# A change to a kernel

A Trainium2 kernel in Tile. Each change is traced through the code before it is run; then its result is given, and at the end why.

## The inputs

From the reference program:

~~~python
kernel_name = 'mk_conv_seq_d4_conv_nhwc64_106bd7'
~~~

The reference program's inputs, by name, type and shape:

~~~text
x: float32 [4, 64, 64, 64]
L0_conv_Wq: float32 [64, 64]
L0_conv_bq: float32 [64]
L0_conv_Wk: float32 [64, 64]
L0_conv_bk: float32 [64]
L0_conv_Wv: float32 [64, 64]
L0_conv_bv: float32 [64]
L0_conv_gamma: float32 [1]
L1_conv_ln1_g: float32 [64]
L1_conv_ln1_b: float32 [64]
L1_conv_pw1_w: float32 [64, 256]
L1_conv_pw1_b: float32 [256]
L1_conv_dw_w: float32 [3, 3, 1, 256]
L1_conv_dw_b: float32 [256]
L1_conv_sca_w: float32 [128, 128]
L1_conv_sca_b: float32 [128]
L1_conv_pw2_w: float32 [128, 64]
L1_conv_pw2_b: float32 [64]
L1_conv_beta: float32 [1, 1, 1, 64]
L1_conv_ln2_g: float32 [64]
L1_conv_ln2_b: float32 [64]
L1_conv_pw3_w: float32 [64, 256]
L1_conv_pw3_b: float32 [256]
L1_conv_pw4_w: float32 [128, 64]
L1_conv_pw4_b: float32 [64]
L1_conv_gamma: float32 [1, 1, 1, 64]
L3_conv_g_W: float32 [64, 32]
L3_conv_g_b: float32 [32]
L3_conv_phi_W: float32 [64, 32]
L3_conv_phi_b: float32 [32]
L3_conv_theta_W: float32 [64, 32]
L3_conv_theta_b: float32 [32]
L3_conv_w_W: float32 [32, 64]
L3_conv_w_b: float32 [64]
L3_conv_gamma: float32 [64]
L3_conv_beta: float32 [64]
~~~

## The kernel

This version passes the check below. Parts that the changes do not touch are left out, as marked.

~~~python
from contextlib import ExitStack
import concourse.bass as bass
import concourse.tile as tile
from concourse import mybir
from concourse.masks import make_identity
from concourse._compat import with_exitstack
F32 = mybir.dt.float32
AF = mybir.ActivationFunctionType
ALU = mybir.AluOpType
AX = mybir.AxisListType
PSUM = bass.MemoryType.PSUM
@with_exitstack
def general_path(ctx: ExitStack, tc: tile.TileContext, a: dict, out: bass.AP):
    nc = tc.nc
    B, H, W, C = a["x"].shape
    N = H * W
    assert (B, H, W, C) == (4, 64, 64, 64)
    EPS1, EPS3 = 1e-6, 1e-3
    const = ctx.enter_context(tc.tile_pool(name="const", bufs=1))
    keep = ctx.enter_context(tc.tile_pool(name="keep", bufs=1))
    big = ctx.enter_context(tc.tile_pool(name="big", bufs=3))
    xp = ctx.enter_context(tc.tile_pool(name="xp", bufs=3))
    wk = ctx.enter_context(tc.tile_pool(name="wk", bufs=8))
    vp = ctx.enter_context(tc.tile_pool(name="vp", bufs=1))
    sm = ctx.enter_context(tc.tile_pool(name="sm", bufs=3))
    pp = ctx.enter_context(tc.tile_pool(name="pp", bufs=2, space=PSUM))
    pa = ctx.enter_context(tc.tile_pool(name="pa", bufs=2, space=PSUM))
    def new_ps():
        return pp.tile([128, 1024], F32, tag="ps", name="ps")
    def new_acc():
        return pa.tile([128, 1024], F32, tag="acc", name="acc")
    def new_wk():
        return wk.tile([128, 1024], F32, tag="wk", name="wk")
    def new_big():
        return big.tile([128, 66 * 66], F32, tag="big", name="big")
    def new_x():
        return xp.tile([128, 32 * 65], F32, tag="x", name="x")[:, 0:2048]
    def new_xp():
        t = xp.tile([128, 32 * 65], F32, tag="x", name="x")
        return t.rearrange("p (w h) -> p w h", h=65)
    mm = nc.tensor.matmul
    act = nc.scalar.activation
    stt = nc.vector.scalar_tensor_tensor
    xr = keep.tile([128, 2, N], F32, name="xr")
    wy = keep.tile([128, 2, W, C], F32, name="wy")
# ... lines 46 to 50 left out
    ident = const.tile([128, 128], F32, name="ident")
    make_identity(nc, ident)
    jmat = const.tile([128, 128], F32, name="jmat")
# ... lines 54 to 56 left out
    cmat = const.tile([128, 128], F32, name="cmat")
    nc.vector.tensor_sub(cmat, ident, jmat)
    bnmat = const.tile([128, 128], F32, name="bnmat")
    nc.gpsimd.memset(bnmat, 1.0 / (B * N))
    ones = const.tile([128, 64], F32, name="ones")
    nc.gpsimd.memset(ones, 1.0)
    eps1 = const.tile([128, 1], F32, name="eps1")
    nc.gpsimd.memset(eps1, EPS1)
    eps3 = const.tile([128, 1], F32, name="eps3")
# ... lines 66 to 72 left out
    col, n_rows = {}, 0
    flat = {}
    for nm in names64 + names32 + names128:
# ... lines 76 to 81 left out
        col[nm] = n_rows
        n_rows += v.shape[0] // 128 if nm in names128 else 1
    rows = const.tile([n_rows, 128], F32, name="rows")
    nc.gpsimd.memset(rows, 0.0)
    for nm in names128:
# ... lines 87 to 90 left out
    for nm in names64 + names32:
# ... lines 92 to 97 left out
    vec = const.tile([128, n_rows], F32, name="vec")
    ps = new_ps()
# ... lines 100 to 104 left out
    def V(nm, i=0, lo=0, hi=128):
        k = col[nm] + i
        return vec[lo:hi, k : k + 1]
    gam0 = const.tile([128, 1], F32, name="gam0")
# ... lines 109 to 111 left out
    def bcast_rows(nm):
        n = a[nm].shape[0]
        t = const.tile([128, n], F32, name="bc_" + nm)
        nc.gpsimd.dma_start(
            out=t, in_=a[nm].rearrange("(o n) -> o n", o=1).to_broadcast([128, n])
        )
        return t
    bv = bcast_rows("L0_conv_bv")
# ... lines 120 to 123 left out
    def load2(nm):
        n = a[nm].shape[1]
        t = const.tile([128, n], F32, name="w_" + nm)
        for d in range(2):
            nc.gpsimd.dma_start(out=t[64 * d : 64 * d + 64, :], in_=a[nm])
        return t
    wv = load2("L0_conv_Wv")
    pw1 = load2("L1_conv_pw1_w")
    pw3 = load2("L1_conv_pw3_w")
    gw = load2("L3_conv_g_W")
    def doubled(nm):
        n = a[nm].shape[1]
        t = const.tile([128, 2, 64], F32, name="d_" + nm)
        if n < 64:
            nc.gpsimd.memset(t, 0.0)
        for d in range(2):
            for e in range(2):
                nc.gpsimd.dma_start(out=t[64 * d : 64 * d + 64, e, 0:n], in_=a[nm])
        return t.rearrange("p e n -> p (e n)")
    wq = doubled("L0_conv_Wq")
# ... lines 144 to 146 left out
    sca = const.tile([128, 128], F32, name="sca")
    nc.gpsimd.dma_start(out=sca, in_=a["L1_conv_sca_w"])
    pw2 = const.tile([128, C], F32, name="pw2")
    nc.gpsimd.dma_start(out=pw2, in_=a["L1_conv_pw2_w"])
    pw4 = const.tile([128, C], F32, name="pw4")
    nc.gpsimd.dma_start(out=pw4, in_=a["L1_conv_pw4_w"])
    www = const.tile([128, 65], F32, name="www")
# ... lines 154 to 157 left out
    diag = const.tile([128, 9, 128], F32, name="diag")
    for k in range(9):
        nc.vector.tensor_scalar_mul(diag[:, k, :], ident, V("L1_conv_dw_w", 2 * k))
    pwb = const.tile([128, 2, 2], F32, name="pwb")
    for i, (w_, sh, bi) in enumerate(
        ((pw1, "L1_conv_ln1_b", "L1_conv_pw1_b"), (pw3, "L1_conv_ln2_b", "L1_conv_pw3_b"))
    ):
        ps = new_ps()
# ... lines 166 to 168 left out
    resb = const.tile([128, 2], F32, name="resb")
    nc.vector.tensor_mul(resb[:, 0:1], V("L1_conv_pw2_b"), V("L1_conv_beta"))
    nc.vector.tensor_mul(resb[:, 1:2], V("L1_conv_pw4_b"), V("L1_conv_gamma"))
    def load_x(bp):
        xs = [new_x(), new_x()]
        for g in range(4):
            ps = new_ps()
            for i in range(8):
                nc.tensor.transpose(
                    ps[:, bass.ts(i, 128)], xr[:, bp, bass.ts(8 * g + i, 128)], ident
                )
            v = ps.rearrange("p (i b h) -> p i b h", i=8, b=2)
            for i, copy in enumerate((nc.vector.tensor_copy, nc.scalar.copy)):
                dst = xs[i][:, bass.ts(g, 512)].rearrange("p (i h) -> p i h", h=H)
                copy(dst, v[:, :, i, :])
        return xs
    def tok(x, s, j):
        if len(x.shape) == 3:
            return x[64 * s : 64 * s + 64, bass.ts(j, 8), 0:64]
        return x[64 * s : 64 * s + 64, bass.ts(j, 512)]
    def layer0(x):
# ... lines 190 to 196 left out
                nc.vector.tensor_scalar_add(q[:, cols], ps[:, 0:512], V("L0_conv_bq"))
                act(k[:, cols], ps[:, 512:1024], AF.Identity, bias=V("L0_conv_bk"))
        v = vp.tile([128, 32, C], F32, tag="v", name="v")
# ... lines 200 to 215 left out
        before = None
        for t in range(33):
            now = None
            if t < 32:
                e = [new_wk() for _ in range(4)]
                nmx = sm.tile([128, 4], F32, tag="nmx", name="nmx")
                sums = sm.tile([128, 4], F32, tag="sums", name="sums")
                vq = sm.tile([128, 4, C], F32, tag="vq", name="vq")
# ... lines 224 to 248 left out
            if now:
                nm = sm.tile([128, 1], F32, tag="nm", name="nm")
                nc.vector.tensor_reduce(nm, nmx, AX.X, ALU.min)
                wr = sm.tile([128, 4], F32, tag="wr", name="wr")
                act(wr, nmx, AF.Exp, bias=nm, scale=-1.0)
                tot = sm.tile([128, 1], F32, tag="tot", name="tot")
                prod = sm.tile([128, 4], F32, tag="prod", name="prod")
                stt(prod, sums, 1.0, wr, ALU.mult, ALU.mult, accum_out=tot)
                rec = sm.tile([128, 1], F32, tag="rec", name="rec")
# ... lines 258 to 288 left out
    def layer1(x):
# ... lines 290 to 316 left out
        ysum = sm.tile([128, 4], F32, tag="ysum", name="ysum")
# ... lines 318 to 347 left out
        ytot = sm.tile([128, 1], F32, tag="ytot", name="ytot")
        nc.vector.tensor_reduce(ytot, ysum, AX.X, ALU.add)
        ps = new_ps()
        mm(ps[:, 0:1], sca, ytot, start=True, stop=True)
        ch = sm.tile([128, 1], F32, tag="ch", name="ch")
        nc.vector.tensor_scalar(ch, ps[:, 0:1], 1.0 / N, V("L1_conv_sca_b"), ALU.mult, ALU.add)
        pw2s = sm.tile([128, C], F32, tag="pw2s", name="pw2s")
# ... lines 355 to 397 left out
    def neg_max(nmr, lhs, rhs, chunks):
        mx = sm.tile([128, 8, 4], F32, tag="mx", name="mx")
# ... lines 400 to 405 left out
        nm = sm.tile([128, 8], F32, tag="nm8", name="nm8")
        nc.vector.tensor_reduce(nm, mx, AX.X, ALU.max, negate=True)
        ps = new_ps()
        nc.tensor.transpose(ps[0:8, 0:128], nm, ident)
        nc.vector.tensor_copy(nmr, ps[0:8, 0:128])
    def layer2(x, b):
# ... lines 412 to 421 left out
        def maxima(ib):
            nmr = sm.tile([8, 128], F32, tag="nmr", name="nmr")
            neg_max(
                nmr,
                lambda r, ic: ko[0:64, bass.ts(ic, 128)],
                lambda r, jc: ko[0:64, bass.ts(jc, 512)],
                range(8 * ib, 8 * ib + 8),
            )
            nc.sync.dma_start(
                out=qm[64:65, bass.ts(ib, 1024)].rearrange("o (t n) -> o t n", t=8), in_=nmr
            )
# ... lines 433 to 480 left out
    def layer3(b):
# ... lines 482 to 502 left out
        gx = vp.tile([128, 32, 33], F32, tag="gx", name="gx")
# ... lines 504 to 519 left out
        def maxima(nb):
            nmr = sm.tile([8, 128], F32, tag="nmr", name="nmr")
# ... lines 522 to 534 left out
        for nb in range(4):
# ... lines 536 to 570 left out
            for r in range(2):
# ... lines 572 to 576 left out
                rec = sm.tile([128, 8], F32, tag="rec8", name="rec8")[p0 : p0 + 64, :]
# ... lines 578 to 584 left out
    xs = None
# ... lines 586 to 592 left out
    def channel_mean(src):
        ps = new_ps()
        for bp in range(2):
            part = sm.tile([128, C], F32, tag="part", name="part")
            nc.vector.tensor_reduce(part, src(bp).rearrange("p w c -> p c w"), AX.X, ALU.add)
            mm(ps[:, 0:C], bnmat, part, start=bp == 0, stop=bp == 1)
        return ps[:, 0:C]
    mean = const.tile([128, C], F32, name="mean")
    nc.vector.tensor_copy(mean, channel_mean(lambda bp: wy[:, bp]))
    def squares(bp):
        nc.vector.tensor_sub(wy[:, bp], wy[:, bp], mean.unsqueeze(1).to_broadcast([128, W, C]))
        t = new_big()[:, 0:N].rearrange("p (w c) -> p w c", c=C)
        act(t, wy[:, bp], AF.Square)
        return t
    scale = const.tile([128, C], F32, name="scale")
    act(scale, channel_mean(squares), AF.Sqrt, bias=eps3)
# ... lines 609 to 621 left out
LO, HI = 1e-26, 1e26
@with_exitstack
def fast_path(ctx: ExitStack, tc: tile.TileContext, a: dict, out: bass.AP, bad):
    nc = tc.nc
    B, H, W, C = a["x"].shape
    N = H * W
    assert (B, H, W, C) == (4, 64, 64, 64)
    EPS1, EPS3 = 1e-6, 1e-3
    const = ctx.enter_context(tc.tile_pool(name="const", bufs=1))
    keep = ctx.enter_context(tc.tile_pool(name="keep", bufs=1))
    big = ctx.enter_context(tc.tile_pool(name="big", bufs=5))
    ep = ctx.enter_context(tc.tile_pool(name="ep", bufs=6))
    tp = ctx.enter_context(tc.tile_pool(name="tp", bufs=2))
    xn = ctx.enter_context(tc.tile_pool(name="xn", bufs=1))
    sm = ctx.enter_context(tc.tile_pool(name="sm", bufs=2))
    pp = ctx.enter_context(tc.tile_pool(name="pp", bufs=3, space=PSUM))
    pa = ctx.enter_context(tc.tile_pool(name="pa", bufs=2, space=PSUM))
    PW = 65
    def new_ps(name="ps"):
        return pp.tile([128, 1024], F32, tag="ps", name=name)
    def new_acc(name="acc"):
        return pa.tile([128, 512], F32, tag="acc", name=name)
    def new_e(name="e"):
        return ep.tile([128, 2048], F32, tag="e", name=name)
    def new_t(name="t"):
        return tp.tile([128, 1024], F32, tag="t", name=name)
    def new_big(name):
        return big.tile([128, 4096], F32, tag="big", name=name)
    def new_pad(name="pad"):
        return big.tile([128, 66 * PW + 2], F32, tag="pad", name=name, bufs=1)
    mm = nc.tensor.matmul
    act = nc.scalar.activation
    stt = nc.vector.scalar_tensor_tensor
    X = keep.tile([128, B, 2048], F32, name="X")
    by_rows = "h (q p w) c -> p h q (w c)"
    rows_x = []
    for b in range(B):
        if b % 2 == 0:
            both = new_big("xr")
        t = both[:, bass.ts(b % 2, 2048)].rearrange("p (q n) -> p q n", n=128)
        src = a["x"][b].rearrange(by_rows, p=2, w=2)
        for g in range(2):
            for p in range(2):
                nc.sync.dma_start(
# ... lines 666 to 668 left out
    ident = const.tile([128, 128], F32, name="ident")
    make_identity(nc, ident)
    cmat = const.tile([128, 128], F32, name="cmat")
    nc.gpsimd.memset(cmat, 0.0)
    sel = new_t("sel")[:, 0:128]
    nc.gpsimd.memset(sel, 0.0)
    for s in range(2):
        nc.gpsimd.memset(cmat[64 * s : 64 * s + 64, 64 * s : 64 * s + 64], -1.0 / C)
        nc.gpsimd.memset(sel[64 * s : 64 * s + 64, s:128:32], 1.0)
    nc.vector.tensor_add(cmat, cmat, ident)
    jsel = const.tile([128, 32], F32, name="jsel")
    nc.vector.tensor_scalar_mul(jsel, sel[:, 0:32], 1.0 / C)
    bsel = const.tile([128, 128], F32, name="bsel")
    ps = new_ps()
    nc.tensor.transpose(ps[:, 0:128], sel, ident)
    nc.vector.tensor_copy(bsel, ps[:, 0:128])
    eps1 = const.tile([128, 1], F32, name="eps1")
    nc.gpsimd.memset(eps1, EPS1)
    eps3 = const.tile([128, 1], F32, name="eps3")
    nc.gpsimd.memset(eps3, EPS3)
    ones = const.tile([128, 64], F32, name="ones")
    nc.gpsimd.memset(ones, 1.0)
    def blocks(nm, weight, n_out, places, width):
        t = const.tile([128, width], F32, name=nm)
        nc.gpsimd.memset(t, 0.0)
        for s, o in places:
            nc.gpsimd.dma_start(out=t[64 * s : 64 * s + 64, o : o + n_out], in_=a[weight])
        return t
    wq = blocks("wq", "L0_conv_Wq", 64, [(s, 64 * e) for s in range(2) for e in range(2)], 128)
    wk = blocks("wk", "L0_conv_Wk", 64, [(0, 0), (1, 64)], 128)
    wv = blocks("wv", "L0_conv_Wv", 64, [(0, 0), (1, 64)], 128)
    names64 = [
        "L0_conv_bq", "L0_conv_bk", "L1_conv_ln1_g", "L1_conv_ln1_b", "L1_conv_pw2_b", "L1_conv_beta",
        "L1_conv_ln2_g", "L1_conv_ln2_b", "L1_conv_pw4_b", "L1_conv_gamma",
        "L3_conv_w_b", "L3_conv_gamma", "L3_conv_beta",
    ]
    names32 = ["L3_conv_theta_b", "L3_conv_phi_b"]
    names128 = ["L1_conv_pw1_b", "L1_conv_dw_b", "L1_conv_pw3_b", "L1_conv_sca_b", "L1_conv_dw_w"]
    col, n_rows = {}, 0
    flat = {}
    for nm in names64 + names32 + names128:
        v = a[nm]
        if len(v.shape) == 4:
            v = v.rearrange("x y z c -> (x y z c)")
        flat[nm] = v
        col[nm] = n_rows
        n_rows += v.shape[0] // 128 if nm in names128 else 1
    rows = new_t("rows")[0:n_rows, 0:128]
    for nm in names128:
        r = flat[nm].shape[0] // 128
        nc.scalar.dma_start(
            out=rows[col[nm] : col[nm] + r, :], in_=flat[nm].rearrange("(r c) -> r c", r=r)
        )
    for nm in names64 + names32:
        n = flat[nm].shape[0]
        nc.scalar.dma_start(
            out=rows[col[nm] : col[nm] + 1, :].rearrange("o (d n) -> o d n", n=n),
            in_=flat[nm].rearrange("(r d n) -> r d n", r=1, d=1).to_broadcast([1, 128 // n, n]),
        )
    vec = const.tile([128, n_rows], F32, name="vec")
    ps = new_ps()
    nc.tensor.transpose(ps[:, :n_rows], rows, ident[:n_rows, :n_rows])
    nc.vector.tensor_copy(vec, ps[:, :n_rows])
    def V(nm, i=0, lo=0, hi=128):
        k = col[nm] + i
        return vec[lo:hi, k : k + 1]
    gam0 = const.tile([128, 1], F32, name="gam0")
    nc.scalar.dma_start(
        out=gam0, in_=a["L0_conv_gamma"].rearrange("(o n) -> o n", o=1).to_broadcast([128, 1])
    )
    def bcast_rows(nm):
        n = a[nm].shape[0]
        t = const.tile([128, n], F32, name="bc_" + nm)
        nc.gpsimd.dma_start(
            out=t, in_=a[nm].rearrange("(o n) -> o n", o=1).to_broadcast([128, n])
        )
        return t
    bv = bcast_rows("L0_conv_bv")
    gb = bcast_rows("L3_conv_g_b")
    pw1 = blocks("pw1", "L1_conv_pw1_w", 256, [(0, 0), (1, 0)], 256)
    sca = const.tile([128, 128], F32, name="sca")
    nc.gpsimd.dma_start(out=sca, in_=a["L1_conv_sca_w"])
    pw2 = const.tile([128, C], F32, name="pw2")
    nc.gpsimd.dma_start(out=pw2, in_=a["L1_conv_pw2_w"])
    pw3 = blocks("pw3", "L1_conv_pw3_w", 256, [(0, 0), (1, 0)], 256)
    pw4 = const.tile([128, C], F32, name="pw4")
    nc.gpsimd.dma_start(out=pw4, in_=a["L1_conv_pw4_w"])
    thw = [
        blocks(f"thw{jj}", "L3_conv_theta_W", 32, [(s, 64 * s + 32 * jj) for s in range(2)], 128)
        for jj in range(2)
    ]
    phw = blocks("phw", "L3_conv_phi_W", 32, [(s, 32 * k) for s in range(2) for k in range(4)], 128)
    gw = blocks("gw", "L3_conv_g_W", 32, [(0, 0), (1, 32)], 64)
    wo = []
    for jj in range(2):
        t = const.tile([128, 128], F32, name=f"wo{jj}")
# ... lines 765 to 769 left out
    pwb = const.tile([128, 2, 2], F32, name="pwb")
    for i, (w_, sh, bi) in enumerate(
        ((pw1, "L1_conv_ln1_b", "L1_conv_pw1_b"), (pw3, "L1_conv_ln2_b", "L1_conv_pw3_b"))
    ):
        ps = new_ps()
        for r in range(2):
            mm(ps[:, r : r + 1], w_[0:64, bass.ts(r, 128)], V(sh, 0, 0, 64), start=True, stop=True)
        nc.vector.tensor_add(pwb[:, i, :], ps[:, 0:2], vec[:, col[bi] : col[bi] + 2])
    resb = const.tile([128, 2], F32, name="resb")
    nc.vector.tensor_mul(resb[:, 0:1], V("L1_conv_pw2_b"), V("L1_conv_beta"))
    nc.vector.tensor_mul(resb[:, 1:2], V("L1_conv_pw4_b"), V("L1_conv_gamma"))
    sums0 = const.tile([128, B, 32], F32, name="sums0")
    sums2 = const.tile([128, B, 32], F32, name="sums2")
    ext3 = const.tile([128, B, 2, 2], F32, name="ext3")
    bst = const.tile([128, B, 2, 2, 6], F32, name="bst")
    def load_x(b):
        for g in range(2):
            ps = new_ps()
            for i in range(8):
                nc.tensor.transpose(ps[:, bass.ts(i, 128)], rows_x[b][:, 8 * g + i, :], ident)
            (nc.vector.tensor_copy if g else nc.scalar.copy)(X[:, b, bass.ts(g, 1024)], ps)
            yield 3.0
    def tok(x, s, j):
        return x[64 * s : 64 * s + 64, bass.ts(j, 512)]
    items, due = [], {}
    def at(i, fn):
        due.setdefault(i, []).append(fn)
    class Lane:
        def __init__(self):
            self.now, self.next, self.gens = 0.0, 0.0, []
        def add(self, *gens):
            if not self.gens:
                self.next = self.now
            self.gens += gens
        def step(self):
            try:
                self.next = max(self.next, self.now - 8.0) + next(self.gens[0])
            except StopIteration:
                self.gens.pop(0)
        def tick(self, us):
            self.now += us
            while self.gens and self.next <= self.now:
                self.step()
        def drain(self):
            while self.gens:
                self.step()
    conv, misc = Lane(), Lane()
    class Image:
        pass
    im = [Image() for _ in range(B)]
    def project0(b):
        x, m = X[:, b], im[b]
        m.q, kv = new_big("q"), new_big("kv")
        m.k = kv[:, 0:2048]
        m.v = kv[:, 2048:4096].rearrange("p (t c) -> p t c", c=C)
        for j in range(4):
            ps = new_ps()
            for s in range(2):
                mm(
                    ps[:, bass.ts(s, 512)], wq[64 * s : 64 * s + 64, :], tok(x, s, j),
                    start=True, stop=True,
                )
            nc.vector.tensor_scalar_add(
                m.q[:, 0:N].rearrange("p (s n) -> p s n", s=2)[:, :, bass.ts(j, 512)],
                ps.rearrange("p (s n) -> p s n", s=2),
                V("L0_conv_bq"),
            )
            yield 3.0
        for j in range(2):
            ps = new_ps()
            for i in range(2):
                mm(ps[:, bass.ts(i, 512)], wk, x[:, bass.ts(2 * j + i, 512)], start=True, stop=True)
            act(m.k[:, bass.ts(j, 1024)], ps, AF.Identity, bias=V("L0_conv_bk"))
            yield 3.0
        for j in range(2):
            ps = new_ps()
            for i in range(8):
                mm(ps[:, bass.ts(i, 128)], x[:, bass.ts(8 * j + i, 128)], wv, start=True, stop=True)
            for s in range(2):
                nc.vector.tensor_add(
                    m.v[:, 16 * s + 8 * j : 16 * s + 8 * j + 8, :],
                    ps.rearrange("p (t s c) -> p t s c", s=2, c=C)[:, :, s, :],
                    bv.unsqueeze(1).to_broadcast([128, 8, C]),
                )
            yield 3.0
    def layer0(b):
        x, m, first = X[:, b], im[b], len(items)
        tiles = {}
        def scores(t):
            es = [new_e() for _ in range(2)]
            zs = sm.tile([128, 4], F32, tag="zs", name="zs", bufs=4)
            vq = sm.tile([128, C], F32, tag="vq", name="vq", bufs=4)
            for g in range(4):
                ps = new_ps()
                for r in range(2):
                    rows_ = slice(64 * r, 64 * r + 64)
                    mm(
                        ps[:, bass.ts(r, 512)], m.q[rows_, bass.ts(t, 128)],
                        m.k[rows_, bass.ts(g, 512)], start=True, stop=True,
                    )
                act(
                    es[g // 2][:, bass.ts(g % 2, 1024)], ps, AF.Exp, bias=SHIFT0,
                    accum_out=zs[:, g : g + 1],
                )
            tiles[t] = es, vq, zs
        def scale(t):
            es, vq, zs = tiles[t]
            tot = sums0[:, b, t : t + 1]
            nc.vector.tensor_reduce(tot, zs, AX.X, ALU.add)
            rec = sm.tile([128, 1], F32, tag="rec", name="rec")
            nc.vector.reciprocal(rec, tot)
            nc.vector.tensor_scalar_mul(vq, m.v[:, t, :], rec)
        def products(p, half):
            accs = [new_acc() for _ in range(2)]
            for t in (2 * p, 2 * p + 1):
                es, vq, _ = tiles[t]
                for g in range(2):
                    for r in range(2):
                        mm(
                            accs[g][64 * r : 64 * r + 64, :], vq,
                            es[half][:, 1024 * g + 512 * r : 1024 * g + 512 * r + 512],
                            start=t == 2 * p, stop=t == 2 * p + 1,
                        )
            for g in range(2):
                xs = x[:, bass.ts(2 * half + g, 512)]
                stt(xs, accs[g], gam0, xs, ALU.mult, ALU.add)
        for t in range(32):
            items.append((lambda t=t: scores(t), 3.6))
        for p in range(16):
            for half in range(2):
                at(first + 2 * p + 2 + half, lambda p=p, half=half: products(p, half))
        for t in range(32):
            at(first + t, lambda t=t: scale(t))
    def norm(x, g, y):
        var = None
        for jp in range(2):
            ps = new_ps()
            for i in range(2):
                mm(ps[:, bass.ts(i, 512)], cmat, x[:, bass.ts(2 * jp + i, 512)], start=True, stop=True)
            t = new_t()
            act(t, ps, AF.Square)
            nc.vector.tensor_copy(y[:, bass.ts(jp, 1024)], ps)
            yield 7.0
            if var is None:
                var = new_ps("var")
            for i in range(2):
                p = 32 * (2 * jp + i)
                mm(var[p : p + 32, 0:512], jsel, t[:, bass.ts(i, 512)], start=True, stop=True)
        t = new_t()
        act(t[:, 0:512], var[:, 0:512], AF.Sqrt, bias=eps1)
        nc.vector.reciprocal(t[:, 512:1024], t[:, 0:512])
        yield 10.0
# ... lines 922 to 932 left out
    def layer1(b):
        x = X[:, b]
        y = xn.tile([128, 2048], F32, tag="xn", name="xn")
        yield from norm(x, V("L1_conv_ln1_g"), y)
        yg = new_big("yg")[:, 0:N].rearrange("p (w h) -> p w h", h=H)
        ysum = sm.tile([128, 4], F32, tag="ysum", name="ysum")
# ... lines 939 to 976 left out
        ytot = sm.tile([128, 1], F32, tag="ytot", name="ytot")
        nc.vector.tensor_reduce(ytot, ysum, AX.X, ALU.add)
        yield 3.5
        ps = new_ps()
        mm(ps[:, 0:1], sca, ytot, start=True, stop=True)
        ch = sm.tile([128, 1], F32, tag="ch", name="ch")
        nc.vector.tensor_scalar(ch, ps[:, 0:1], 1.0 / N, V("L1_conv_sca_b"), ALU.mult, ALU.add)
        pw2s = sm.tile([128, C], F32, tag="pw2s", name="pw2s")
# ... lines 985 to 999 left out
        z = xn.tile([128, 2048], F32, tag="xn", name="xn")
# ... lines 1001 to 1021 left out
    def features2(b):
        x = X[:, b]
        im[b].ko = ko = new_big("ko")
        kv = ko[:, 0:N].rearrange("p (a e n) -> p a e n", e=2, n=128)
        for g in range(2):
            ps = new_ps()
            for i in range(8):
                nc.tensor.transpose(ps[:, bass.ts(i, 128)], x[:, bass.ts(8 * g + i, 128)], ident)
            for e in range(2):
                src = ps[64 * e : 64 * e + 64, :].rearrange("p (a n) -> p a n", n=128)
                for d, copy in enumerate((nc.vector.tensor_copy, nc.scalar.copy)):
                    copy(kv[64 * d : 64 * d + 64, bass.ts(g, 8), e, :], src)
            yield 7.0
    def layer2(b):
        x, m, first = X[:, b], im[b], len(items)
        xw = x.rearrange("p (w h) -> p w h", h=H)
        m.ph = None
        m.zs = sm.tile([128, 32, 4], F32, tag="zs2", name="zs2")
        es, acc = {}, {}
        quads = ((0, 0), (1, 0), (0, 1), (1, 1))
        def scores(n):
            ib = n // 8
            for jb in range(4 * (n % 8), 4 * (n % 8) + 4):
                ps = new_ps()
                for r, c in quads:
                    rows_ = slice(64 * r, 64 * r + 64)
                    mm(
                        ps[64 * c : 64 * c + 64, bass.ts(r, 512)],
                        m.ko[rows_, 128 * jb + 64 * c : 128 * jb + 64 * c + 64],
                        m.ko[rows_, bass.ts(2 * ib + r, 512)], start=True, stop=True,
                    )
                if jb % 2 == 0:
                    e = new_e()
                es[n, jb] = e[:, bass.ts(jb % 2, 1024)]
                act(es[n, jb], ps, AF.Exp, bias=SHIFT2, accum_out=m.zs[:, jb, ib : ib + 1])
# ... lines 1057 to 1072 left out
        def turn(ib):
            ps = new_ps()
            for i in range(4):
                nc.tensor.transpose(
                    ps[:, bass.ts(i, 128)], m.ph[:, 2048 + 128 * i : 2176 + 128 * i], ident
                )
            nc.vector.tensor_copy(
                m.ph[:, bass.ts(ib, 512)].rearrange("p (r q h) -> p q r h", r=2, q=4),
                ps[:, 0:512].rearrange("p (q r h) -> p q r h", q=4, r=2),
            )
# ... lines 1083 to 1087 left out
    def close2(b):
        x, m = X[:, b], im[b]
        nc.vector.tensor_reduce(sums2[:, b, :], m.zs, AX.X, ALU.add)
        rz = sm.tile([128, 32], F32, tag="rz2", name="rz2")
        nc.vector.reciprocal(rz, sums2[:, b, :])
        for i in range(4):
            d = m.ph[:, bass.ts(i, 512)].rearrange("p (w h) -> p w h", h=H)
            nc.vector.tensor_mul(d, d, rz[:, bass.ts(i, 8)].unsqueeze(2).to_broadcast([128, 8, H]))
            xs = x[:, bass.ts(i, 512)]
            nc.vector.tensor_add(xs, xs, m.ph[:, bass.ts(i, 512)])
            yield 2.0
    wys = {}
    def open3(b):
        x, m = X[:, b], im[b]
        m.tg = new_big("tg")
        m.th = m.tg[:, 0:1024]
        m.gx = m.tg[:, 1024:2048].rearrange("p (t d) -> p t d", d=32)
        ps = new_ps()
        for nb in range(2):
            for jj in range(2):
                mm(
                    ps[:, bass.ts(nb, 512)], thw[jj], x[:, bass.ts(2 * nb + jj, 512)],
                    start=jj == 0, stop=jj == 1,
                )
        nc.vector.tensor_scalar_add(m.th, ps, V("L3_conv_theta_b"))
        yield 3.5
        for j in range(4):
            ps = new_ps()
            for s in range(2):
                mm(
                    ps[:, bass.ts(s, 512)], phw[64 * s : 64 * s + 64, :], tok(x, s, j),
                    start=True, stop=True,
                )
            nc.vector.tensor_scalar_add(
                m.ph[:, 0:N].rearrange("p (s n) -> p s n", s=2)[:, :, bass.ts(j, 512)],
                ps.rearrange("p (s n) -> p s n", s=2), V("L3_conv_phi_b"),
            )
            yield 3.5
        ps = new_ps()
        for t in range(16):
            mm(ps[:, bass.ts(t, 64)], x[:, bass.ts(t, 128)], gw, start=True, stop=True)
        for s in range(2):
            nc.vector.tensor_add(
                m.gx[:, bass.ts(s, 16), :],
                ps.rearrange("p (t s d) -> p t s d", s=2, d=32)[:, :, s, :],
                gb.unsqueeze(1).to_broadcast([128, 16, 32]),
            )
        yield 3.5
    def layer3(b):
        m, first = im[b], len(items)
        es, st = {}, {}
        def scores(n):
            nb, mc = n // 32, n % 32
            e = es[n] = new_e()
            tiles = [new_ps(), new_ps()]
            for k in range(4):
                rows_ = slice(32 * k, 32 * k + 32)
                mm(
                    tiles[k // 2][:, bass.ts(k % 2, 512)], m.ph[rows_, bass.ts(mc, 128)],
                    m.th[rows_, bass.ts(nb, 512)], start=True, stop=True,
                )
            for kp in range(2):
                act(e[:, bass.ts(kp, 1024)], tiles[kp], AF.Exp)
# ... lines 1151 to 1175 left out
        def totals():
            z, yz = st["z"], st["yz"]
            for k in range(4):
                mm(
                    z[32 * k : 32 * k + 32, :], ones[:, 0:32], m.tg[:, 2048 + 512 * k : 2560 + 512 * k],
                    start=False, stop=True,
                )
            nc.scalar.copy(yz[:, 512:1024], z)
            nc.vector.reciprocal(yz[:, 512:1024], yz[:, 512:1024])
            nc.vector.tensor_mul(yz[:, 0:512], yz[:, 0:512], yz[:, 512:1024])
        def close(nb):
# ... lines 1187 to 1194 left out
            wy = wys[b][:, bass.ts(nb, 1024)]
            act(wy, ps, AF.Identity, bias=V("L3_conv_w_b"))
            for i in range(2):
                nc.vector.bn_stats(bst[:, b, nb, i, :], wy[:, bass.ts(i, 512)])
            for i, op in enumerate((ALU.max, ALU.min)):
                nc.vector.tensor_reduce(ext3[:, b, nb, i : i + 1], yz[:, 512:1024], AX.X, op)
        for n in range(64):
            items.append((lambda n=n: scores(n), 1.0))
            at(first + n + 2, lambda n=n: products(n))
            if n % 32 == 31:
                at(first + n + (2 if n == 63 and b < 2 else 4), totals)
                at(first + n + 8, lambda n=n: close(n // 32))
    conv_from, misc_from, misc_to = {}, {}, {}
    for b in range(B):
        if b:
            misc_to[len(items)] = True
        layer0(b)
        if b + 1 < B:
            gens = [load_x(i) for i in range(1, B)] if b == 0 else []
            misc_from[32 * b + 2 if b == 0 else 32 * b + 16] = gens + [project0(b + 1)]
        conv_from[32 * b + 34] = layer1(b)
    misc_from[112] = [features2(0)]
    for b in range(B):
        misc_to[len(items)] = True
        f = len(items)
        layer2(b)
        more = [features2(b + 1)] if b + 1 < B else []
        if b == 0:
            misc_from[f + 16] = more
        else:
            misc_from[f + 3] = [close2(b - 1), open3(b - 1)]
            misc_from[f + 22] = more
            misc_to[len(items)] = True
            layer3(b - 1)
    f = len(items)
    misc_from[f - 56] = [close2(B - 1), open3(B - 1)]
    misc_to[f] = True
    layer3(B - 1)
    for gen in (load_x(0), project0(0)):
        for _ in gen:
            pass
    def run():
        for i in range(max(max(due) + 1, len(items))):
            if i in misc_to:
                misc.drain()
            if i in misc_from:
                misc.add(*misc_from[i])
            if i in conv_from:
                conv.add(conv_from[i])
            us = 1.0
            if i < len(items):
                fn, us = items[i]
                fn()
            for lane in (conv, misc):
                lane.tick(us)
            for fn in due.get(i, []):
                fn()
            for lane in (conv, misc):
                lane.tick(us)
    with tc.manual_schedule(engines={mybir.EngineType.PE, mybir.EngineType.Activation, mybir.EngineType.DVE}):
        run()
    half = new_t("half")[:, 0:128]
    for i in range(2):
        nc.vector.tensor_scalar_mul(half[:, 64 * i : 64 * i + 64], ident[:, 0:64], 0.5)
    for i in range(2):
        cols = slice(64 * i, 64 * i + 64)
        stt(half[:, cols], ident[:, 64:128], 0.5, half[:, cols], ALU.mult, ALU.add)
    mv = sm.tile([128, 2], F32, tag="mv", name="mv")
    nc.vector.bn_aggr(mv, bst.rearrange("p b n i s -> p (b n i s)"))
    ps = new_ps()
    mm(ps[:, 0:1], half, mv[:, 0:1], start=True, stop=True)
    mean = sm.tile([128, 1], F32, tag="mean", name="mean")
    nc.vector.tensor_copy(mean, ps[:, 0:1])
    dm = sm.tile([128, 1], F32, tag="dm", name="dm")
# ... lines 1269 to 1272 left out
    scale = sm.tile([128, 1], F32, tag="scale", name="scale")
# ... lines 1274 to 1276 left out
    shift = sm.tile([128, 1], F32, tag="shift", name="shift")
# ... lines 1278 to 1305 left out
    good = sm.tile([128, 3], F32, tag="good", name="good")
# ... lines 1307 to 1313 left out
    ps = new_ps()
    mm(ps[0:1, 0:3], ones[:, 0:1], good, start=True, stop=True)
    cnt = sm.tile([1, 1], F32, tag="cnt", name="cnt")
# ... lines 1317 to 1319 left out
def conv_seq_kernel(ctx: ExitStack, tc: tile.TileContext, a: dict, out: bass.AP):
    nc = tc.nc
    flag = ctx.enter_context(tc.tile_pool(name="flag", bufs=1))
    bad = flag.tile([1, 1], mybir.dt.int32, name="bad")
    fast_path(tc, a, out, bad)
    n_bad = nc.values_load(bad[0:1, 0:1], min_val=0, max_val=1 << 20)
    with tc.If(n_bad > 0):
        general_path(tc, a, out)
_INS = [
# ... lines 1329 to 1335 left out
_OUTS = [((4, 64, 64, 64), "float32")]
def kernel(**inputs):
# ... lines 1338 to 1344 left out
    for name in _INS:
        v = _np.ascontiguousarray(inputs[name])
        arrays[f"in_{name}_dram"] = v
        args[name] = nc.dram_tensor(
            f"in_{name}_dram", v.shape, _mybir.dt.from_np(v.dtype), kind="ExternalInput"
        ).ap()
    outs = [
        nc.dram_tensor(f"out_{i}_dram", shape, _mybir.dt.from_np(_np.dtype(dtype)), kind="ExternalOutput").ap()
        for i, (shape, dtype) in enumerate(_OUTS)
# ... lines 1354 to 1359 left out
~~~

## The check

Each version is built for the chip and then run in the instruction-level simulator with its race detector on. The run must end, and the outputs must be finite and agree with the reference within bounds. A version can fail by a data race, a semaphore race, a deadlock, NaN or inf, wrong values, a read of memory that it has not written, or a refusal by the build. The simulator fills memory that was never written with NaN and refuses most reads of bytes that still belong to an earlier tile. Tile gives a tile its slot at its first write; tiles of one tag take their slots in the order in which the code first writes them, while other ready work may be reordered; a deadlock over slots is found when the kernel is built.

## Change 1, to the kernel above

~~~diff
--- before.py
+++ after.py
@@ -655,50 +655,46 @@
     X = keep.tile([128, B, 2048], F32, name="X")
     by_rows = "h (q p w) c -> p h q (w c)"
     rows_x = []
-    for b in range(B):
+    def fetch_x(b, queues):
         if b % 2 == 0:
-            both = new_big("xr")
-        t = both[:, bass.ts(b % 2, 2048)].rearrange("p (q n) -> p q n", n=128)
+            fetch_x.both = new_big("xr")
+        t = fetch_x.both[:, bass.ts(b % 2, 2048)].rearrange("p (q n) -> p q n", n=128)
         src = a["x"][b].rearrange(by_rows, p=2, w=2)
         for g in range(2):
             for p in range(2):
-                nc.sync.dma_start(
+                queues[g].dma_start(
                     out=t[64 * p : 64 * p + 64, bass.ts(g, 8)], in_=src[p, :, bass.ts(g, 8)]
                 )
         rows_x.append(t)
+    qk = const.tile([64, 128], F32, name="qk")
+    nc.scalar.dma_start(out=qk[:, 0:64], in_=a["L0_conv_Wq"])
+    nc.scalar.dma_start(out=qk[:, 64:128], in_=a["L0_conv_Wk"])
+    bq = const.tile([64, 1], F32, name="bq")
+    nc.scalar.dma_start(out=bq, in_=a["L0_conv_bq"].rearrange("(n o) -> n o", o=1))
+    fetch_x(0, (nc.sync, nc.scalar))
+    gam0 = const.tile([128, 1], F32, name="gam0")
+    nc.sync.dma_start(
+        out=gam0, in_=a["L0_conv_gamma"].rearrange("(o n) -> o n", o=1).to_broadcast([128, 1])
+    )
     ident = const.tile([128, 128], F32, name="ident")
     make_identity(nc, ident)
-    cmat = const.tile([128, 128], F32, name="cmat")
-    nc.gpsimd.memset(cmat, 0.0)
-    sel = new_t("sel")[:, 0:128]
-    nc.gpsimd.memset(sel, 0.0)
-    for s in range(2):
-        nc.gpsimd.memset(cmat[64 * s : 64 * s + 64, 64 * s : 64 * s + 64], -1.0 / C)
-        nc.gpsimd.memset(sel[64 * s : 64 * s + 64, s:128:32], 1.0)
-    nc.vector.tensor_add(cmat, cmat, ident)
-    jsel = const.tile([128, 32], F32, name="jsel")
-    nc.vector.tensor_scalar_mul(jsel, sel[:, 0:32], 1.0 / C)
-    bsel = const.tile([128, 128], F32, name="bsel")
-    ps = new_ps()
-    nc.tensor.transpose(ps[:, 0:128], sel, ident)
-    nc.vector.tensor_copy(bsel, ps[:, 0:128])
-    eps1 = const.tile([128, 1], F32, name="eps1")
-    nc.gpsimd.memset(eps1, EPS1)
-    eps3 = const.tile([128, 1], F32, name="eps3")
-    nc.gpsimd.memset(eps3, EPS3)
-    ones = const.tile([128, 64], F32, name="ones")
-    nc.gpsimd.memset(ones, 1.0)
     def blocks(nm, weight, n_out, places, width):
         t = const.tile([128, width], F32, name=nm)
         nc.gpsimd.memset(t, 0.0)
         for s, o in places:
             nc.gpsimd.dma_start(out=t[64 * s : 64 * s + 64, o : o + n_out], in_=a[weight])
         return t
-    wq = blocks("wq", "L0_conv_Wq", 64, [(s, 64 * e) for s in range(2) for e in range(2)], 128)
-    wk = blocks("wk", "L0_conv_Wk", 64, [(0, 0), (1, 64)], 128)
     wv = blocks("wv", "L0_conv_Wv", 64, [(0, 0), (1, 64)], 128)
+    def bcast_rows(nm):
+        n = a[nm].shape[0]
+        t = const.tile([128, n], F32, name="bc_" + nm)
+        nc.gpsimd.dma_start(
+            out=t, in_=a[nm].rearrange("(o n) -> o n", o=1).to_broadcast([128, n])
+        )
+        return t
+    bv = bcast_rows("L0_conv_bv")
     names64 = [
-        "L0_conv_bq", "L0_conv_bk", "L1_conv_ln1_g", "L1_conv_ln1_b", "L1_conv_pw2_b", "L1_conv_beta",
+        "L1_conv_ln1_g", "L1_conv_ln1_b", "L1_conv_pw2_b", "L1_conv_beta",
         "L1_conv_ln2_g", "L1_conv_ln2_b", "L1_conv_pw4_b", "L1_conv_gamma",
         "L3_conv_w_b", "L3_conv_gamma", "L3_conv_beta",
     ]
@@ -716,34 +712,21 @@
     rows = new_t("rows")[0:n_rows, 0:128]
     for nm in names128:
         r = flat[nm].shape[0] // 128
-        nc.scalar.dma_start(
+        nc.sync.dma_start(
             out=rows[col[nm] : col[nm] + r, :], in_=flat[nm].rearrange("(r c) -> r c", r=r)
         )
     for nm in names64 + names32:
         n = flat[nm].shape[0]
-        nc.scalar.dma_start(
+        nc.sync.dma_start(
             out=rows[col[nm] : col[nm] + 1, :].rearrange("o (d n) -> o d n", n=n),
             in_=flat[nm].rearrange("(r d n) -> r d n", r=1, d=1).to_broadcast([1, 128 // n, n]),
         )
     vec = const.tile([128, n_rows], F32, name="vec")
-    ps = new_ps()
-    nc.tensor.transpose(ps[:, :n_rows], rows, ident[:n_rows, :n_rows])
-    nc.vector.tensor_copy(vec, ps[:, :n_rows])
+    for b in range(1, B):
+        fetch_x(b, (nc.sync, nc.sync))
     def V(nm, i=0, lo=0, hi=128):
         k = col[nm] + i
         return vec[lo:hi, k : k + 1]
-    gam0 = const.tile([128, 1], F32, name="gam0")
-    nc.scalar.dma_start(
-        out=gam0, in_=a["L0_conv_gamma"].rearrange("(o n) -> o n", o=1).to_broadcast([128, 1])
-    )
-    def bcast_rows(nm):
-        n = a[nm].shape[0]
-        t = const.tile([128, n], F32, name="bc_" + nm)
-        nc.gpsimd.dma_start(
-            out=t, in_=a[nm].rearrange("(o n) -> o n", o=1).to_broadcast([128, n])
-        )
-        return t
-    bv = bcast_rows("L0_conv_bv")
     gb = bcast_rows("L3_conv_g_b")
     pw1 = blocks("pw1", "L1_conv_pw1_w", 256, [(0, 0), (1, 0)], 256)
     sca = const.tile([128, 128], F32, name="sca")
@@ -767,17 +750,63 @@
             p = 64 * s + 32 * jj
             nc.gpsimd.dma_start(out=t[p : p + 32, 64 * s : 64 * s + 64], in_=a["L3_conv_w_W"])
         wo.append(t)
+    wq = const.tile([128, 128], F32, name="wq")
+    bqk = const.tile([128, 1], F32, name="bqk")
+    cmat = const.tile([128, 128], F32, name="cmat")
+    nc.gpsimd.memset(cmat, 0.0)
+    sel = new_t("sel")[:, 0:128]
+    nc.gpsimd.memset(sel, 0.0)
+    for s in range(2):
+        nc.gpsimd.memset(cmat[64 * s : 64 * s + 64, 64 * s : 64 * s + 64], -1.0 / C)
+        nc.gpsimd.memset(sel[64 * s : 64 * s + 64, s:128:32], 1.0)
+    jsel = const.tile([128, 32], F32, name="jsel")
+    bsel = const.tile([128, 128], F32, name="bsel")
+    eps1 = const.tile([128, 1], F32, name="eps1")
+    nc.gpsimd.memset(eps1, EPS1)
+    eps3 = const.tile([128, 1], F32, name="eps3")
+    nc.gpsimd.memset(eps3, EPS3)
+    ones = const.tile([128, 64], F32, name="ones")
+    nc.gpsimd.memset(ones, 1.0)
     pwb = const.tile([128, 2, 2], F32, name="pwb")
-    for i, (w_, sh, bi) in enumerate(
-        ((pw1, "L1_conv_ln1_b", "L1_conv_pw1_b"), (pw3, "L1_conv_ln2_b", "L1_conv_pw3_b"))
-    ):
+    resb = const.tile([128, 2], F32, name="resb")
+    def fold_qk():
         ps = new_ps()
-        for r in range(2):
-            mm(ps[:, r : r + 1], w_[0:64, bass.ts(r, 128)], V(sh, 0, 0, 64), start=True, stop=True)
-        nc.vector.tensor_add(pwb[:, i, :], ps[:, 0:2], vec[:, col[bi] : col[bi] + 2])
-    resb = const.tile([128, 2], F32, name="resb")
-    nc.vector.tensor_mul(resb[:, 0:1], V("L1_conv_pw2_b"), V("L1_conv_beta"))
-    nc.vector.tensor_mul(resb[:, 1:2], V("L1_conv_pw4_b"), V("L1_conv_gamma"))
+        for i in range(2):
+            nc.tensor.transpose(ps[0:64, bass.ts(i, 64)], qk[:, bass.ts(i, 64)], ident[0:64, 0:64])
+        t = new_e("qkt")[0:64, 0:256]
+        nc.vector.tensor_copy(
+            t.rearrange("p (i d n) -> p i d n", i=2, d=2),
+            ps[0:64, 0:128].rearrange("p (i n) -> p i n", i=2).unsqueeze(2).to_broadcast([64, 2, 2, 64]),
+        )
+        ps = new_ps()
+        mm(ps[:, 0:128], t[:, 0:128], t[:, 128:256], start=True, stop=True)
+        mm(ps[:, 512:513], t[:, 128:256], bq, start=True, stop=True)
+        nc.vector.tensor_copy(wq, ps[:, 0:128])
+        nc.vector.tensor_copy(bqk, ps[:, 512:513])
+    def setup():
+        nc.vector.tensor_add(cmat, cmat, ident)
+        nc.vector.tensor_scalar_mul(jsel, sel[:, 0:32], 1.0 / C)
+        ps = new_ps()
+        nc.tensor.transpose(ps[:, 0:128], sel, ident)
+        nc.tensor.transpose(ps[:, 512 : 512 + n_rows], rows, ident[:n_rows, :n_rows])
+        nc.vector.tensor_copy(bsel, ps[:, 0:128])
+        nc.vector.tensor_copy(vec, ps[:, 512 : 512 + n_rows])
+        yield 5.0
+        ps = new_ps()
+        for i, (w_, sh, bi) in enumerate(
+            ((pw1, "L1_conv_ln1_b", "L1_conv_pw1_b"), (pw3, "L1_conv_ln2_b", "L1_conv_pw3_b"))
+        ):
+            for r in range(2):
+                mm(
+                    ps[:, 2 * i + r : 2 * i + r + 1], w_[0:64, bass.ts(r, 128)], V(sh, 0, 0, 64),
+                    start=True, stop=True,
+                )
+            nc.vector.tensor_add(
+                pwb[:, i, :], ps[:, 2 * i : 2 * i + 2], vec[:, col[bi] : col[bi] + 2]
+            )
+        nc.vector.tensor_mul(resb[:, 0:1], V("L1_conv_pw2_b"), V("L1_conv_beta"))
+        nc.vector.tensor_mul(resb[:, 1:2], V("L1_conv_pw4_b"), V("L1_conv_gamma"))
+        yield 3.0
     sums0 = const.tile([128, B, 32], F32, name="sums0")
     sums2 = const.tile([128, B, 32], F32, name="sums2")
     ext3 = const.tile([128, B, 2, 2], F32, name="ext3")
@@ -819,39 +848,31 @@
     im = [Image() for _ in range(B)]
     def project0(b):
         x, m = X[:, b], im[b]
-        m.q, kv = new_big("q"), new_big("kv")
-        m.k = kv[:, 0:2048]
-        m.v = kv[:, 2048:4096].rearrange("p (t c) -> p t c", c=C)
-        for j in range(4):
-            ps = new_ps()
-            for s in range(2):
-                mm(
-                    ps[:, bass.ts(s, 512)], wq[64 * s : 64 * s + 64, :], tok(x, s, j),
-                    start=True, stop=True,
-                )
-            nc.vector.tensor_scalar_add(
-                m.q[:, 0:N].rearrange("p (s n) -> p s n", s=2)[:, :, bass.ts(j, 512)],
-                ps.rearrange("p (s n) -> p s n", s=2),
-                V("L0_conv_bq"),
-            )
-            yield 3.0
-        for j in range(2):
-            ps = new_ps()
-            for i in range(2):
-                mm(ps[:, bass.ts(i, 512)], wk, x[:, bass.ts(2 * j + i, 512)], start=True, stop=True)
-            act(m.k[:, bass.ts(j, 1024)], ps, AF.Identity, bias=V("L0_conv_bk"))
-            yield 3.0
-        for j in range(2):
-            ps = new_ps()
-            for i in range(8):
-                mm(ps[:, bass.ts(i, 128)], x[:, bass.ts(8 * j + i, 128)], wv, start=True, stop=True)
-            for s in range(2):
-                nc.vector.tensor_add(
-                    m.v[:, 16 * s + 8 * j : 16 * s + 8 * j + 8, :],
-                    ps.rearrange("p (t s c) -> p t s c", s=2, c=C)[:, :, s, :],
-                    bv.unsqueeze(1).to_broadcast([128, 8, C]),
-                )
-            yield 3.0
+        m.q, yv = new_big("q"), new_big("yv")
+        m.y = yv[:, 0:2048]
+        m.v = yv[:, 2048:4096].rearrange("p (t c) -> p t c", c=C)
+        for j, w in ((0, "q"), (0, "v"), (1, "q"), (2, "q"), (1, "v"), (3, "q")):
+            ps = new_ps()
+            if w == "q":
+                for s in range(2):
+                    mm(
+                        ps[:, bass.ts(s, 512)], wq[64 * s : 64 * s + 64, :], tok(x, s, j),
+                        start=True, stop=True,
+                    )
+                nc.vector.tensor_scalar_add(
+                    m.q[:, 0:N].rearrange("p (s n) -> p s n", s=2)[:, :, bass.ts(j, 512)],
+                    ps.rearrange("p (s n) -> p s n", s=2), bqk,
+                )
+            else:
+                for i in range(8):
+                    mm(ps[:, bass.ts(i, 128)], x[:, bass.ts(8 * j + i, 128)], wv, start=True, stop=True)
+                for s in range(2):
+                    nc.vector.tensor_add(
+                        m.v[:, 16 * s + 8 * j : 16 * s + 8 * j + 8, :],
+                        ps.rearrange("p (t s c) -> p t s c", s=2, c=C)[:, :, s, :],
+                        bv.unsqueeze(1).to_broadcast([128, 8, C]),
+                    )
+            yield 3.4
     def layer0(b):
         x, m, first = X[:, b], im[b], len(items)
         tiles = {}
@@ -865,7 +886,7 @@
                     rows_ = slice(64 * r, 64 * r + 64)
                     mm(
                         ps[:, bass.ts(r, 512)], m.q[rows_, bass.ts(t, 128)],
-                        m.k[rows_, bass.ts(g, 512)], start=True, stop=True,
+                        x[rows_, bass.ts(g, 512)], start=True, stop=True,
                     )
                 act(
                     es[g // 2][:, bass.ts(g % 2, 1024)], ps, AF.Exp, bias=SHIFT0,
@@ -891,8 +912,11 @@
                             start=t == 2 * p, stop=t == 2 * p + 1,
                         )
             for g in range(2):
-                xs = x[:, bass.ts(2 * half + g, 512)]
-                stt(xs, accs[g], gam0, xs, ALU.mult, ALU.add)
+                cols = bass.ts(2 * half + g, 512)
+                stt(
+                    (x if p == 15 else m.y)[:, cols], accs[g], gam0,
+                    (m.y if p else x)[:, cols], ALU.mult, ALU.add,
+                )
         for t in range(32):
             items.append((lambda t=t: scores(t), 3.6))
         for p in range(16):
@@ -1211,7 +1235,7 @@
         layer0(b)
         if b + 1 < B:
             gens = [load_x(i) for i in range(1, B)] if b == 0 else []
-            misc_from[32 * b + 2 if b == 0 else 32 * b + 16] = gens + [project0(b + 1)]
+            misc_from[32 * b + 16] = gens + [project0(b + 1)]
         conv_from[32 * b + 34] = layer1(b)
     misc_from[112] = [features2(0)]
     for b in range(B):
@@ -1230,10 +1254,14 @@
     misc_from[f - 56] = [close2(B - 1), open3(B - 1)]
     misc_to[f] = True
     layer3(B - 1)
-    for gen in (load_x(0), project0(0)):
-        for _ in gen:
+    def run():
+        fold_qk()
+        for _ in load_x(0):
             pass
-    def run():
+        first = project0(0)
+        next(first)
+        misc.add(first)
+        conv_from[3] = setup()
         for i in range(max(max(due) + 1, len(items))):
             if i in misc_to:
                 misc.drain()
~~~

### Trace

1. The diff, in order.
 - `fetch_x(b, queues)` replaces the load loop (tag `big`). New const tiles `qk` [64,128] and `bq` [64,1]; `gam0` moves up.
 - The `cmat`, `sel`, `jsel`, `bsel`, `eps`, `ones` block moves down; `wq`/`wk` loads go; `bv` moves up; two names leave `names64`.
 - `rows` loads move to sync; images 1..3 are fetched after them; the `vec` transpose moves.
 - `fold_qk` writes `wq` and `bqk` (tags `e`, `ps`). `setup` holds the moved PE and DVE work.
 - `project0` drops `k`, makes `m.y` and interleaves q and v.
 - `layer0` scores read `x`; products use `m.y`.
 - `misc_from` becomes 16 for b=0; `run` starts with the fold, `load_x(0)` and one `project0(0)` step.

2. Fetch. b=0 and b=2 call `new_big("xr")`; b=1 and b=3 use the stored attribute. `rows_x` is appended as 0,1,2,3, so `rows_x[b]` keeps its meaning. For b=0, g=0 goes on sync and g=1 on scalar, into disjoint columns. Completion order across queues is unknown, but both writes are tracked on the tile that `load_x` transposes, so each read waits on its writer.

3. Does the folded algebra hold? The transposes give Wq^T in `ps[0:64,0:64]` and Wk^T in 64:128. The copy writes t as (i,d,n), so t[:,0:128] is Wq^T twice and t[:,128:256] Wk^T twice. The Trainium skill states a matmul gives lhsT.T @ rhs: the first is Wq·Wk^T tiled 2 by 2, the second Wk·bq twice. `project0` then gives q' = Wk·Wq^T·x + Wk·bq. The dropped part, q·bk, is constant over keys and cancels when `vq` is scaled by 1/`tot`. The key layout also matches: the old `wk` was block diagonal, so `k` had the partitions 64r+c and columns of `x`. Values hold up to fp32 rounding.

4. Operands of the fold. Columns 0:128 lie in the first bank of `ps`, 512:513 in the second. The copy reads a PSUM view broadcast to [64,2,2,64], one tensor input and three free dims, as in `turn`; t, `qk` and `bq` start at partition 0 with 64 contraction rows. `wq` and `bqk` are fully written by DVE before the first `project0` step. Legal.

5. Who writes `vec` and the others before use? `conv_from[3] = setup()`. At i=3 `conv.now` is 21.6; the first tick makes 25.2, so `setup` runs its first part and `next` is 26.6. The second tick makes 28.8, so part two runs. `layer1(0)` is added at 34. `project0` no longer calls `V`, and `features2`/`open3` come later. In part one `rows` and `sel` transpose into different banks. In part two both iterations share one bank with start=True; the flag clears written-bits, not data, in disjoint columns, and the DVE read against the next PE write is ordered by Tile. `n_rows` falls from 40 to 38: 11 + 2 + 25, each row filled by its DMA.

6. Is q or v late for image 0? `next(first)` does q j=0, covering t 0..3 and 16..19. At i=0 `scores(0)` uses t=0; the first tick (now 3.6, next 0) does v j=0, then, with next 3.4, q j=1. Then `scale(0)` reads v t=0, written. The second tick (7.2) does q j=2. At i=1 the ticks at 10.8 and 14.4 do v j=1 and q j=3. t=4 needs j=1 at i=4; t=8 needs v j=1 at i=8. All are early enough.

7. Later images. At 16 misc receives six `load_x` steps of 3.0 and six projection steps of 3.4, about 38, against 7.2 per item; `misc_to[32]` drains the rest anyway. Images 1..3 are therefore in `X` before their projection.

8. Does `x` change while it is still a key? p=0 writes `m.y` from `x`; p=1..14 updates `m.y`; p=15 writes `x` at `first + 32` and `first + 33`. The last scores run at `first + 31`. The halves cover columns 0:1024 and 1024:2048, so every `m.y` column is written at p=0 before its read at p=1. `conv_from[32*b+34]` starts `layer1` after the last write. No stale or unwritten read.

9. Does the longer life of `yv` jam `big` (5 slots)? At the start there are xr01, xr23, q0, yv0; q1 takes the fifth. yv1 needs a slot that the two xr tiles free, and `load_x(1..3)` precede it in the same lane. yv0 ends at 33, before `yg` at 34. At 48: q1, yv1, yg, q2, yv2 make five, as before. yv1 now ends at 65; no new user of `big` comes before `layer1(1)` is queued at 66. At the end yv3 ends at 129; beside it are ko0, at most a yg and a ph. No cycle in the printed order; the site of the ph allocation is left out.

10. Other tags. `t` has two slots: `rows` first, `sel` second, both last read in `setup`; the norms come after 34. `e` has six: `qkt` is last read by the fold's matmuls, ahead of `scores(0)` on PE, so e tiles of t=0..2 find six slots. At i=3 half 0 of t=0 and t=1 has been released by `products(0,0)`, giving the two needed, as before.

11. Space in bytes per partition. X 32768, big 81920, pad 17184 (padded to 32), ep 49152, tp 8192, xn 8192: 197408. Old const, padded to 32, 11520; visible sm 3648; flag 32. Total 212608 against about 212,800 usable. The change adds `qk` 512, `bq` 32, `bqk` 32 and drops `wk` 512; `vec` pads to 160 either way: 212672, leaving under 200. Tiles in unseen lines cannot be counted, yet the old version fitted and growth is 64 bytes.

12. Removed waits. The moved PE and DVE blocks take their tracked dependences along: `cmat` is memset on GpSimd before `setup` adds `ident`, and `eps1` before the norms. No hand-written semaphore was present.

13. Weighing. No fault was found. The riskiest new access is the score matmul's direct read of `x` while residuals accumulate; `(x if p == 15 else m.y)[:, cols]` with due times `first + 32` and later closes it. The small residue is the tight SBUF total and the unseen lines. Forecast: the version passes.

Verdict before the run: it passes the check (chance of passing: 88 in 100).

### Result

The version passed the check. It also gave the right result on a Trainium2 chip.

## Why change 1 passed

A near version deadlocked:

~~~text
DeadlockException: Deadlock detected!
Tile qkt_222 (needed by I-223, InstTensorCopy from kernel.py::777) is waiting for a slot of tag 't' of pool 'tp' (bufs=2); all of that tag's slots are held by rows_110, sel_193.
Tile pad_2277 (needed by I-2278, InstMemset from kernel.py::965) is waiting for a slot of tag 'pad' (without tag= or offset=, a tile's tag is its name) of pool 'big' (bufs=1); all of that tag's slots are held by pad_1800.
If the tiles on a line above must be live at the same time, raise bufs= for their tag or give some of them another tag.
  line 1383, in kernel: with _tile.TileContext(nc) as tc:
~~~

From that version to this one:

~~~diff
--- before.py
+++ after.py
@@ -774,5 +774,5 @@
         for i in range(2):
             nc.tensor.transpose(ps[0:64, bass.ts(i, 64)], qk[:, bass.ts(i, 64)], ident[0:64, 0:64])
-        t = new_t("qkt")[0:64, 0:256]
+        t = new_e("qkt")[0:64, 0:256]
         nc.vector.tensor_copy(
             t.rearrange("p (i d n) -> p i d n", i=2, d=2),
~~~

The easiest place to break was the scratch tile of `fold_qk`. Tag `t` of pool `tp` has `bufs=2`. `rows` is filled by DMA and `sel` by GpSimd memsets before `run()`, and both stay live until the transposes in `setup()`. That generator is queued by `conv_from[3] = setup()`, while `fold_qk()` is the first call in `run()`. PE and DVE are under `tc.manual_schedule`, so `setup` cannot move ahead of the fold.

The near version wrote `t = new_t("qkt")[0:64, 0:256]`. The message says qkt_222, needed by InstTensorCopy I-223, waits for tag `t`, whose slots are held by rows_110 and sel_193. Their last readers stand behind that copy, so the wait closes on itself. The message's second line, pad_2277 behind pad_1800, is likely a consequence of the same stall.

This version writes `t = new_e("qkt")[0:64, 0:256]`. Tag `e` has `bufs=6`, and no `e` tile is written before the fold. Its slot is freed by the fold's own two matmuls, ahead of the first scores.

The rule: a tile whose tag is full waits until some holder's last use, read or write, is done. If every holder's last reader must come later on the same ordered engines, behind the waiting write or work that needs its tile, the build deadlocks. The slot wait is in the message; the order is in the code.

The trace in hindsight. Step 10 decided it: it put `rows` and `sel` in the two `t` slots until `setup`, and `qkt` in `e`, released by the fold's matmuls. It did not spell out that `qkt` in `t` would deadlock. Recounted: `n_rows` 11 + 2 + 25 = 38; lane times 21.6, 25.2, 26.6, 28.8; visible total 212672 with under 200 left. Steps 9 and 11 rested partly on left-out lines, the ph allocation and uncounted tiles; the result settles that slots and space suffice. The separate chip run also gave the right result with the folded weights of step 3.

To carry over. When setup work is deferred into a fixed engine order, list which tiles it keeps live, and check that no tile written earlier in that order needs a slot of the same full tag.
